# Reordered routing of the last batch at the start of the expert phase, on VectorE and TensorE

A Trainium2 kernel in raw Bass, reviewed for correctness before it was run.

## The reference

~~~python
import numpy as np
import jax
import jax.numpy as jnp
def _softmax(x, axis=-1):
    return jax.nn.softmax(x, axis=axis)
def _gelu(x):
    return jax.nn.gelu(x, approximate=True)
def _silu(x):
    return jax.nn.silu(x)
def _sigmoid(x):
    return jax.nn.sigmoid(x)
def _layernorm(x, axis=-1, eps=1e-05):
    m = jnp.mean(x, axis=axis, keepdims=True)
    v = jnp.var(x, axis=axis, keepdims=True)
    return (x - m) / jnp.sqrt(v + eps)
def _scatter_add(tgt, idx, src, axis=0):
    return tgt.at[idx].add(src)
def _segment_sum(src, seg, n):
    return jax.ops.segment_sum(src, seg, n)
kernel_name = 'mk_flamingo_gated_d1_seqx_r4_95759a'
def setup_inputs(seed: int=0):
    np.random.seed(seed)
    _w = jnp.asarray
    def _rec_inputs():
        import jax
        import jax.numpy as jnp
        _rk = jax.random.key(seed)
        x = 7.22e-05 + 1 * jax.random.normal(jax.random.fold_in(_rk, 1), (16, 128, 512), jnp.float32)
        _lenS = 128 - jax.random.randint(jax.random.fold_in(_rk, 7), (16,), 0, max(1, 128 // 4) + 1, jnp.int32)
        _lenS2 = 128 - jax.random.randint(jax.random.fold_in(_rk, 8), (16,), 0, max(1, 128 // 4) + 1, jnp.int32)
        _ctx_2048P = jax.random.normal(jax.random.fold_in(_rk, 11), (16, 16, 512), jnp.float32)
        _ctx_2048c = jax.random.dirichlet(jax.random.fold_in(_rk, 511), 0.3 * jnp.ones((16,), jnp.float32), (16, 128))
        _ctx_2048t = jnp.einsum('bsk,bkd->bsd', _ctx_2048c, _ctx_2048P)
        _ctx_2048t = _ctx_2048t * jax.lax.rsqrt(jnp.mean(jnp.square(_ctx_2048t)) + 1e-12) * 0.953939
        ctx_2048 = 4.13588e-05 + 0.999923 * (_ctx_2048t + 0.3 * jax.random.normal(jax.random.fold_in(_rk, 611), (16, 128, 512), jnp.float32))
        _g = jax.random.normal(jax.random.fold_in(_rk, 9001), (2, 1), jnp.float32)
        _g = jnp.sign(_g) * jnp.maximum(jnp.abs(_g), 1.0) + (_g == 0) * 1.0
        g_xattn = _g[0]
        g_ffn = _g[1]
        return (x, ctx_2048, g_xattn, g_ffn)
    x, ctx_2048, g_xattn, g_ffn = _rec_inputs()
    def _L0_xattn_setup():
        import jax, jax.numpy as jnp
        import numpy as np
        N_HEAD = 8
        key = jax.random.key(seed)
        k1, k2, k3 = jax.random.split(key, 3)
        b, d, m = (4, 256, 512)
        c, n = (256, 512)
        q = jax.random.normal(k1, (b, d, m), dtype=jnp.float32)
        k = jax.random.normal(k2, (d // d * b, d, n), dtype=jnp.float32).reshape(b, d, n)
        v = jax.random.normal(k3, (b, c, n), dtype=jnp.float32)
        return {'q': q, 'k': k, 'v': v}
    _L0_xattn_all = _L0_xattn_setup()
    _L0_xattn_in = {k: v for k, v in _L0_xattn_all.items() if k in ()}
    del _L0_xattn_all
    def _L0_ffn_setup():
        import jax, jax.numpy as jnp
        import numpy as np
        B, S, H, E = (4, 512, 512, 8)
        key = jax.random.key(seed)
        k_x, k_wg, k_w, k_b = jax.random.split(key, 4)
        x = jax.random.normal(k_x, (B, S, H), dtype=jnp.float32)
        wg = jax.random.normal(k_wg, (H, E), dtype=jnp.float32) * (1.0 / np.sqrt(H))
        W = jax.random.normal(k_w, (E, H, H), dtype=jnp.float32) * (1.0 / np.sqrt(H))
        b = jax.random.normal(k_b, (E, H), dtype=jnp.float32) * 0.01
        return {'x': x, 'wg': wg, 'W': W, 'b': b}
    _L0_ffn_all = _L0_ffn_setup()
    _L0_ffn_in = {k: v for k, v in _L0_ffn_all.items() if k in ('wg', 'W', 'b')}
    del _L0_ffn_all
    return {'x': x, 'ctx_2048': ctx_2048, 'g_xattn': g_xattn, 'g_ffn': g_ffn, 'L0_ffn_wg': _L0_ffn_in['wg'], 'L0_ffn_W': _L0_ffn_in['W'], 'L0_ffn_b': _L0_ffn_in['b']}
def reference(x, ctx_2048, g_xattn, g_ffn, L0_ffn_wg, L0_ffn_W, L0_ffn_b):
    import jax
    import jax.numpy as jnp
    def _L0_xattn_ref(q, k, v):
        import jax, jax.numpy as jnp
        import numpy as np
        N_HEAD = 8
        b, d, m = q.shape
        c = v.shape[1]
        h = N_HEAD
        qh = q.reshape(b * h, d // h, m)
        kh = k.reshape(b * h, d // h, -1)
        vh = v.reshape(b * h, c // h, -1)
        scale = 1.0 / jnp.sqrt(jnp.asarray(d // h, dtype=q.dtype))
        qk = jnp.einsum('bdm,bdn->bmn', qh, kh) * scale
        sm = jax.nn.softmax(qk, axis=-1)
        ret = jnp.einsum('bmn,bcn->bcm', sm, vh)
        return ret.reshape(b, c, m)
    def _L0_ffn_ref(x, wg, W, b):
        import jax, jax.numpy as jnp
        import numpy as np
        B, S, H, E = (4, 512, 512, 8)
        Bv, Sv, Hv = x.shape
        Ev = W.shape[0]
        xt = x.reshape(-1, Hv)
        logits = xt @ wg
        probs = jax.nn.softmax(logits, axis=-1)
        idx = jnp.argmax(probs, axis=-1)
        gate = jnp.take_along_axis(probs, idx[:, None], axis=1)
        onehot = jax.nn.one_hot(idx, Ev, dtype=x.dtype)
        expert_out = jnp.einsum('nh,eoh->neo', xt, W) + b[None, :, :]
        combine = onehot * gate
        out = jnp.einsum('ne,neo->no', combine, expert_out)
        return out.reshape(Bv, Sv, Hv)
    x = x + jnp.tanh(g_xattn[0]) * _L0_xattn_ref(_layernorm(x, axis=-1), ctx_2048, ctx_2048)
    x = x + jnp.tanh(g_ffn[0]) * _L0_ffn_ref(_layernorm(x, axis=-1), L0_ffn_wg, L0_ffn_W, L0_ffn_b)
    return x
_drawn_inputs = setup_inputs
def setup_inputs(seed=0):
    import zlib
    import numpy as np
    out = dict(_drawn_inputs(seed))
    spreads = {}
    factors = {'L0_ffn_b': 8.0}
    for name, (base, spread) in spreads.items():
        noise = np.random.default_rng([zlib.crc32(name.encode()), seed]).standard_normal(out[name].shape)
        drawn = base * np.exp(spread * noise) if base else spread * noise
        out[name] = jnp.asarray(drawn.astype(out[name].dtype))
    for name, factor in factors.items():
        out[name] = (out[name] * factor).astype(out[name].dtype)
    return out
~~~

## The kernel before

This version passed the check below.

Parts that the change does not touch are left out, as marked.

~~~python
import concourse.bass as bass
from concourse import mybir
from contextlib import ExitStack
F32, BF16, I32, U32 = mybir.dt.float32, mybir.dt.bfloat16, mybir.dt.int32, mybir.dt.uint32
ALU = mybir.AluOpType
ACT = mybir.ActivationFunctionType
AX = mybir.AxisListType
NB, ROWS, DM = 16, 128, 512
NH, DH = 8, 16
NG, NJ = 2, 4
NC = DM // 128
STEPS = NG * NC
NP = 3
TERMS = 6
KS = TERMS * DH
KA = 128
EPS = 1e-5
NE = 8
NT = NB * ROWS
CAP = NT
NSLOT = NT // 128 + NE - 1
EARLY = -(-((NB - 2) * ROWS - 127 * NE) // 128)
NONE = 2 * NT
REC = 2 * DM + 4
NREC = 4
RING_FIRST, RING_BATCH = 33, 34
DVE_BATCH, POOL_BATCH = 15, 15
class Batch:
# ... lines 29 to 31 left out
    def known(self, b):
        return isinstance(self.b, int) and self.b == b
    def plus(self, n):
        return Batch(self.i, self.p + n) if n >= 0 else Batch(self.i - 1, self.p + n + 2)
class Chain:
    def __init__(self, eng, sem):
# ... lines 38 to 48 left out
class Turns:
    def __init__(self, base):
        self.base = base
        self.odd = base if isinstance(base, int) else RING_FIRST
    def at(self, n):
        return self.base + n
# ... lines 55 to 60 left out
def build(nc, x_rows, x_perm, k_perm, v_t, w_t, wg_t, bias, g_attn, g_ffn, out):
    ctx = ExitStack()
    with ctx:
        def sb(name, shape, dt=F32):
            return ctx.enter_context(nc.sbuf_tensor(name, shape, dt))
        def sem(name):
            return ctx.enter_context(nc.semaphore(name))
        parts_dram = nc.dram_tensor("parts_dram", [NB, 2, NP, ROWS, DM], BF16, kind="Internal").ap()
        recs_dram = nc.dram_tensor("recs_dram", [NT, REC], F32, kind="Internal").ap()
        table_dram = nc.dram_tensor("table_dram", [NE * CAP, 1], I32, kind="Internal").ap()
# ... lines 71 to 134 left out
        bias_sb = stack_words[:, 0:NE * DM].rearrange("p (e n) -> p e n", e=NE)
        y_out = [stack_words[:, (NE + r) * DM:(NE + r + 1) * DM] for r in range(NREC)]
        recs_in = [prep[:, r * REC:(r + 1) * REC] for r in range(3)]
        recs_in.append(sb("rec_buf", [128, REC])[:])
# ... lines 139 to 154 left out
        ps_scores = ctx.enter_context(nc.psum_tensor("ps_scores", [128, 2, 2, DM], F32))
        ps_ring = ctx.enter_context(nc.psum_tensor("ps_ring", [128, 2, DM], F32))
        ps_pv = ctx.enter_context(nc.psum_tensor("ps_pv", [128, NG, DM], F32))
# ... lines 158 to 193 left out
        slots_ready, expert_ready = sem("slots_ready"), sem("expert_ready")
        tokens_in, tokens_f, cols_ready = sem("tokens_in"), sem("tokens_f"), sem("cols_ready")
        rec_in = [sem(f"rec_in{r}") for r in range(NREC)]
        f_xt_full, f_xt_ready = sem("f_xt_full"), sem("f_xt_ready")
        y_full, y_read, y_ready = sem("y_full"), sem("y_read"), sem("y_ready")
        y_stored = [sem(f"y_stored{r}") for r in range(NREC)]
        STACK_CONSTS, VALUE_CONSTS = 3, 4
        DVE_CONSTS = 17
        POOL_CONSTS = 13
# ... lines 203 to 205 left out
        def rounds(eng, emit, after_first=None):
            for n in range(2):
                emit(Batch(n // 2, n % 2), n > 0, False, True, True)
            start = after_first() if after_first else None
            with eng.Fori(1, 6) as i:
                for p in range(2):
                    B = Batch(i, p)
                    if start is not None:
                        start[0].base, start[0].n = (i - 1) * (2 * start[2]) + (start[1] + p * start[2]), 0
                    emit(B, True, True, True, True)
                    if start is not None:
                        assert start[0].n == start[2], (start[0].n, start[2])
            if start is not None:
                start[0].base, start[0].n = start[1] + 10 * start[2], 0
            for n in range(12, NB):
                emit(Batch(n // 2, n % 2), True, True, n + 1 < NB, n + 3 < NB)
        @block.sync
        def _(sp):
# ... lines 224 to 240 left out
            def load_stack(B, g):
# ... lines 242 to 252 left out
                for first, n in ((0, 3), (3, 2), (5, 1)):
                    sp.dma_start(k_stack[first * DH:(first + n) * DH, B.p, g].rearrange("p j m -> p (j m)"),
                                 mine[1, g, 0:n].rearrange("t c m -> (t c) m")).then_inc(stack_in[B.p][g], 16)
                if B.known(0) and g == 0:
                    sp.wait_ge(pads_in, 16)
                sp.dma_start(q_stack[KS:KS + NP, B.p, g].rearrange("p j m -> p (j m)"),
# ... lines 259 to 314 left out
        def _(pool):
# ... lines 316 to 386 left out
            def split_maxima(B, g):
                if g == 1:
                    pool.wait_ge(ring_free, ring_of(B).at(1 if B.known(NB - 1) else 2))
                else:
                    pool.wait_ge(ring_free, start_turns.at(18) if B.known(0) else ring_of(B.plus(-1)).at(19))
                stand_alone(pool)
                chain.add(nc.gpsimd.tensor_copy(shift_parts[:, g, 0], shift[:, g]))
# ... lines 394 to 402 left out
            def store_tokens(B):
                pool.wait_ge(dest_ready, B.b + 1)
                stand_alone(pool)
                if isinstance(B.b, int) and B.b == 0:
                    pool.wait_ge(table_set, 16)
                pool.indirect_dma_start(table_dram, bass.IndirectOffsetOnAxis(ap=dest_i[:, 0:1], axis=0),
                                        token_i[:], None).then_inc(table_out, 16)
            def read_slots(first, slots, batches):
                pool.wait_ge(slots_ready, 1 if first == 0 else 2)
                pool.wait_ge(table_out, 16 * batches)
                pool.indirect_dma_start(slot_tokens[0:slots], None, table_blocks,
                                        bass.IndirectOffsetOnAxis(ap=slot_block[0:slots, 0:1], axis=0),
                                        bounds_check=NE * CAP // 128 - 1, oob_is_err=False).then_inc(tokens_in, 16)
            def gather(s, r):
                stored = (NB - 2 if s < EARLY else NB) * ROWS
                pool.indirect_dma_start(recs_in[r], None, recs_dram[0:stored],
                                        bass.IndirectOffsetOnAxis(ap=token_cols[:, s:s + 1], axis=0),
                                        bounds_check=stored - 1, oob_is_err=False).then_inc(rec_in[r], 16)
            def scatter(s, r):
                pool.wait_ge(y_ready, s + 1)
                pool.indirect_dma_start(out, bass.IndirectOffsetOnAxis(ap=token_cols[:, s:s + 1], axis=0),
                                        y_out[r], None,
                                        bounds_check=NT - 1, oob_is_err=False).then_inc(y_stored[r], 16)
            for n in range(3):
                B = Batch(n // 2, n % 2)
# ... lines 428 to 434 left out
            def emit(B, prev, prev2, nxt, prep):
# ... lines 436 to 444 left out
                if prev:
                    rstd2(B.plus(-1))
                if prev2 and not B.known(NB - 1):
                    store_tokens(B.plus(-2))
                if B.known(NB - 1):
                    read_slots(0, EARLY, NB - 2)
                    pool.wait_ge(rec_out[1], 16 * (NB // 2 - 1))
                    pool.wait_ge(cols_ready, 1)
                    for r in range(NREC):
                        gather(r, r)
                if nxt:
# ... lines 456 to 464 left out
            for s in range(NSLOT):
                if s == 2:
                    store_tokens(last)
                if s == 3:
                    read_slots(EARLY, NSLOT - EARLY, NB)
                scatter(s, s % NREC)
                if s + NREC == EARLY:
                    pool.wait_ge(cols_ready, 2)
                    for p in range(2):
                        pool.wait_ge(rec_out[p], 16 * NB // 2)
                if s + NREC < NSLOT:
                    gather(s + NREC, s % NREC)
            for r in range(NREC):
                pool.wait_ge(y_stored[r], 16 * len(range(r, NSLOT, NREC)))
        @block.scalar
        def _(act):
# ... lines 481 to 519 left out
            for n in range(3):
                B = Batch(n // 2, n % 2)
# ... lines 522 to 526 left out
            def emit(B, prev, prev2, nxt, prep):
                for k in range(STEPS):
                    exps(B, k)
                    if k == 1 and prev:
                        read_high(B.plus(-1))
                    if k == 1 and prep:
                        norm1(B.plus(3))
                    if k == 2 and prev2:
                        sum_gate(B.plus(-2))
                    if k == 2 and prep:
                        cast_high(B.plus(3), 1)
                        cast_high(B.plus(3), 0)
                    if k == 3 and prep:
                        cast_mid(B.plus(3))
                    if k == (5 if B.known(NB - 1) else 4) and prev:
                        norm2(B.plus(-1))
                    if k == 5:
                        read_low(B)
                    if k == 7 and prev:
                        take_rows(B.plus(-1))
            rounds(act, emit)
# ... lines 548 to 565 left out
        def _(dve):
# ... lines 567 to 573 left out
            steps += [lambda: nc.vector.tensor_scalar(high_half[:], low_half[:], -1.0, 1.0, ALU.mult, ALU.add),
# ... lines 575 to 578 left out
                      lambda: nc.vector.memset(up_to[:], 0.0)]
            steps += [lambda: nc.vector.tensor_scalar(low_gate[:], low_half[:], gates[:, 2:3], None, ALU.mult),
                      lambda: nc.vector.tensor_scalar(high_gate[:], high_half[:], gates[:, 2:3], None, ALU.mult)]
            assert len(first_steps) == VALUE_CONSTS and len(first_steps + steps) == DVE_CONSTS
            def set_constants(steps, first):
                for n, step in enumerate(steps):
                    step().then_inc(dve_const, 1)
                    dve.wait_ge(dve_const, first + n + 1)
            def maximum(u, n, k, c):
                g, j = divmod(k, NJ)
                dve.wait_ge(ring_full, u.at(n + 1))
                nc.vector.tensor_reduce(neg_max[:, g, j, c:c + 1], ps_ring[:, u.slot(n)], AX.X, ALU.max,
                                        negate=True).then_inc(ring_free, 1)
            def take_maxima(B, u, n, g):
                dve.wait_ge(ring_full, u.at(n + 1))
                wait(dve, shift_in[g], B.b * 48)
                nc.vector.tensor_copy(shift[:, g], ps_ring[0:NJ * NC, u.slot(n), 0:128]).then_inc(ring_free, 1)
            def stats1(B):
                dve.wait_ge(xk_in, B.b * 32 + 32)
# ... lines 598 to 602 left out
            def turn_sums(B, g):
                if g == 0:
                    dve.wait_ge(low_read, B.b + 1)
                else:
                    dve.wait_ge(pv_done, B.b * STEPS + STEPS)
                nc.vector.transpose(den_turned[:, g], ps_pv[:, g]).then_inc((low_turned, high_turned)[g], 1)
            def invert_sums(B, g):
                dve.wait_ge((low_turned, high_turned)[g], B.b + 1)
                at = DH if g == 0 else 0
                chain.add(nc.vector.reciprocal(recip[:, g], den_turned[:, g].rearrange("p (t c) -> p t c", c=32)[:, :, at]))
            def spread_sums(g):
                chain.settle()
                to = 0 if g == 0 else DH
                chain.add(nc.vector.tensor_copy(recip_turned[:].rearrange("p (t c) -> p t c", c=32)[:, :, to:to + DH],
                                                recip[:, g].unsqueeze(2).to_broadcast([128, DM // 32, DH])))
# ... lines 618 to 635 left out
            def find_expert(B):
                chain.settle()
                nc.vector.tensor_scalar(neg_top[:], top[:, 0:1], -1.0, None, ALU.mult).then_inc(top_ready, 1)
                chain.add(nc.vector.max_index(top_at[:], top[:], logits[:]))
            def expert_number(B):
                chain.settle()
                chain.add(nc.vector.tensor_copy(top_f[:], top_at[:, 0:1]))
            def mark_expert(B):
                chain.settle()
                nc.vector.tensor_scalar(onehot[:], expert_iota[:], top_f[:], None, ALU.is_equal).then_inc(onehot_ready, 1)
            def take_ranks(B, bank):
                dve.wait_ge(ranks_full, B.b + 1)
# ... lines 648 to 662 left out
            def next_tokens(B):
                chain.settle()
                nc.vector.tensor_scalar(token_f[:], token_f[:], float(ROWS), None, ALU.add).then_inc(dest_ready, 1)
            def invert_gate(B):
                dve.wait_ge(gate_summed, B.b + 1)
                chain.add(nc.vector.reciprocal(gate_inv[:], gate_sum[:]))
            def store_gate(B):
                chain.settle()
                nc.vector.tensor_scalar(rec[:, B.p, 2 * DM:2 * DM + 1], gate_inv[:], gates[:, 3:4], None,
                                        ALU.mult).then_inc(gate_ready, 1)
            def find_slots(early):
                dve.wait_ge(ranks_taken, NB - 2 if early else NB)
                steps = [
                    lambda: nc.vector.scalar_tensor_tensor(counts_n[:], expert_iota[:], -float(CAP), count[:], ALU.mult,
                                                           ALU.add)]
                if early:
                    steps += [lambda: nc.vector.tensor_scalar(counts_n[:], counts_n[:], -127.0, None, ALU.add)]
                steps += [
                    lambda: nc.vector.tensor_tensor(fill[:], counts_n[:].unsqueeze(2).to_broadcast([128, NE, NB]),
# ... lines 682 to 685 left out
                steps += [
                    lambda: nc.vector.tensor_tensor(tri[:], up_to[:],
                                                    tiles[:].unsqueeze(1).to_broadcast([128, NE, NE]), ALU.mult),
                    lambda: nc.vector.reduce_sum(ends[:], tri[:], AX.X),
                    lambda: nc.vector.tensor_scalar(passed[:], ends[:], slot_iota[:], None, ALU.is_le),
                    lambda: nc.vector.reduce_sum(slot_f[:, 0:1], passed[:], AX.X),
                    lambda: nc.vector.tensor_scalar(slot_f[:, 2:3], slot_f[:, 0:1], float(NE - 1), None, ALU.min),
                    lambda: nc.vector.tensor_tensor(skip[:], taken[:, 1:NE + 1], taken[:, 0:NE], ALU.subtract),
                    lambda: nc.vector.tensor_tensor(skip[:], skip[:], tiles[:], ALU.subtract),
                    lambda: nc.vector.tensor_scalar(skip[:], skip[:], float(CAP // 128), None, ALU.add),
                    lambda: nc.vector.tensor_tensor(skip[:], skip[:], passed[:], ALU.mult),
                    lambda: nc.vector.reduce_sum(slot_f[:, 1:2], skip[:], AX.X),
# ... lines 698 to 711 left out
            def take_experts(first, slots, value):
                dve.wait_ge(experts_full, value)
                nc.vector.tensor_copy(slot_expert[0:1, first:first + slots],
                                      ps_ring[0:1, 0, 0:slots]).then_inc(expert_ready, 1)
            def tokens_to_float(value):
                dve.wait_ge(tokens_in, 16 * value)
                nc.vector.tensor_copy(slot_tokens_f[:], slot_tokens[:]).then_inc(tokens_f, 1)
            def take_columns(first, slots, value):
                dve.wait_ge(tokens_full, value)
                nc.vector.tensor_copy(token_cols[:, first:first + slots], ps_ring[:, 1, 0:slots]).then_inc(cols_ready, 1)
            def empty_slots():
                dve.wait_ge(cols_ready, 1)
                chain.add(nc.vector.memset(slot_tokens_f[:], float(NONE)))
                chain.settle()
                chain.add(nc.vector.tensor_copy(slot_tokens[:], slot_tokens_f[:]))
            def combine(s, i, r):
                e = nc.vector.value_load(slot_expert[0:1, bass.ds(s, 1)],
                                         min_val=0, max_val=NE - 1)
# ... lines 730 to 760 left out
                take_ranks(B, bank)
                mask_places(B)
                sum_places(B)
                number_tokens(B)
                next_tokens(B)
            def emit(B, prev, prev2, nxt, prep):
                u, n = ring_of(B), 0
                for k in range(STEPS):
                    for c in range(NC):
                        at = k, c
                        if nxt:
                            maximum(u, n, k, c)
                            n += 1
                        if at == (0, 0):
                            take_maxima(B, u, n, 1)
                            n += 1
                        if at == (NC, 0) and nxt:
                            take_maxima(B.plus(1), u, n, 0)
                            n += 1
                        if prep and at == (0, 2):
                            stats1(B.plus(3))
                        if prep and at == (0, 3):
                            mean1(B.plus(3))
                        if prev2:
                            routed = B.plus(-2)
                            if at == (1, 0):
                                take_logits(routed)
                            if at == (1, 1):
                                find_top(routed)
                            if at == (1, 2):
                                find_expert(routed)
                            if at == (1, 3):
                                expert_number(routed)
                            if at == (2, 0):
                                mark_expert(routed)
                            if at == (2, 3):
                                invert_gate(routed)
                            if at == (3, 0):
                                store_gate(routed)
                            if B.known(NB - 1):
                                if at == (2, 0):
                                    place_tokens(routed, ps_ring[:, 0])
                                    find_slots(True)
                            else:
                                if at == (3, 0):
                                    take_ranks(routed, ranks_bank)
                                if at == (3, 1):
                                    mask_places(routed)
                                if at == (3, 2):
                                    sum_places(routed)
                                if at == (3, 3):
                                    number_tokens(routed)
                                if at == (4, 1):
                                    next_tokens(routed)
                        if prev:
                            attended = B.plus(-1)
                            if at == (0, 3):
                                turn_sums(attended, 1)
                            if at == (1, 0):
                                invert_sums(attended, 1)
                            if at == (1, 1):
                                spread_sums(1)
                            if at == (1, 2):
                                turn_back(attended)
                            if at == (3, 2):
                                stats2(attended)
                            if at == (3, 3):
                                mean2(attended)
                        if at == (6, 2):
                            turn_sums(B, 0)
                        if B.known(NB - 1) and at == (6, 2):
                            tokens_to_float(1)
                        if at == (7, 1):
                            invert_sums(B, 0)
                        if at == (7, 2):
                            spread_sums(0)
                        if B.known(NB - 1) and at == (7, 2):
                            take_experts(0, EARLY, 1)
                            take_columns(0, EARLY, 1)
                            empty_slots()
            rounds(dve, emit, lambda: (chain, chain.n, DVE_BATCH))
            def choose(B):
                take_logits(B)
                find_top(B)
                find_expert(B)
                expert_number(B)
                mark_expert(B)
            def add_attention(B):
                dve.wait_ge(high_read, B.b + 1)
                chain.add(nc.vector.tensor_tensor(num[:], low_num[:], high_num[:], ALU.add))
                chain.settle()
                dve.wait_ge(recip_ready, B.b + 1)
                dve.wait_ge(x_loaded, B.b * 16 + 16)
                dve.wait_ge(rec_out[B.p], B.i * 16)
                chain.add(nc.vector.tensor_tensor(num[:], num[:], den[:], ALU.mult))
                chain.settle()
                chain.add(nc.vector.tensor_tensor(rec[:, B.p, DM:2 * DM], num[:], x_in[:], ALU.add))
                chain.settle()
                chain.add(nc.vector.bn_stats(st2[:], rec[:, B.p, DM:2 * DM]))
            last = Batch(7, 1)
            turn_sums(last, 1)
            invert_sums(last, 1)
            spread_sums(1)
            turn_back(last)
            choose(last.plus(-1))
            add_attention(last)
            mean2(last)
            place_tokens(last.plus(-1), ps_ring[:, 0])
            invert_gate(last.plus(-1))
            store_gate(last.plus(-1))
            dve.wait_ge(bias_in, 16)
            dve.wait_ge(expert_ready, 1)
            combine(0, 0, 0)
            combine(1, 0, 1)
            choose(last)
            place_tokens(last, ps_ring[:, 1])
            combine(2, 0, 2)
            invert_gate(last)
            store_gate(last)
            find_slots(False)
            combine(3, 0, 3)
            tokens_to_float(2)
            combine(4, 1, 0)
            take_experts(EARLY, NSLOT - EARLY, 2)
            take_columns(EARLY, NSLOT - EARLY, 2)
            for s in range(5, 2 * NREC):
                combine(s, s // NREC, s % NREC)
            dve.wait_ge(expert_ready, 2)
            with dve.Fori(2, NSLOT // NREC) as i:
                for r in range(NREC):
                    combine(i * NREC + r, i, r)
            for s in range(NSLOT // NREC * NREC, NSLOT):
                combine(s, s // NREC, s % NREC)
        @block.tensor
        def _(pe):
            def scores_for_max(B, u, n, k, chunks=range(NC)):
                g, j = divmod(k, NJ)
                if j == 0 and 0 in chunks:
                    pe.wait_ge(stack_in[B.p][g], B.i * (16 * 7) + 16 * 7)
                for c in chunks:
                    wait(pe, ring_free, u.free(n + c))
                    nc.tensor.matmul(ps_ring[:, u.slot(n + c)], q_stack[0:KA, B.p, g, j, c * 128:(c + 1) * 128],
                                     k_stack[0:KA, B.p, g, j], start=True, stop=True).then_inc(ring_full, 1)
            def turn_maxima(B, u, n, g):
                pe.wait_ge(ring_free, u.free(max(n, 1)))
                nc.tensor.transpose(ps_ring[0:NJ * NC, u.slot(n), 0:128], neg_max[:, g].rearrange("p j c -> p (j c)"),
                                    identity[:]).then_inc(ring_full, 1)
            def scores(B, k, jp):
                g, c = divmod(k, NC)
                if c == 0 and jp == 0:
                    pe.wait_ge(shift_in[g], B.b * 48 + 48)
                wait(pe, exp_done, B.b * (2 * STEPS) + (2 * k + jp - 1))
                for j in (2 * jp, 2 * jp + 1):
                    last = nc.tensor.matmul(ps_scores[:, jp, j % 2], k_stack[0:KA, B.p, g, j, c * 128:(c + 1) * 128],
                                            q_stack[0:KA, B.p, g, j], start=True, stop=True)
                last.then_inc(scores_ready, 1)
            def values(B, k):
                g, c = divmod(k, NC)
                pe.wait_ge(exp_done, B.b * (2 * STEPS) + (2 * k + 2))
                if k == 0:
                    pe.wait_ge(v_ready, B.b + 1)
                if c == 0:
                    wait(pe, (low_turned, high_read)[g], B.b)
                    if not isinstance(B.b, int) or B.b > 1:
                        pe.wait_ge((logits_taken, ranks_taken)[g], B.b - 1)
                for j in range(NJ):
                    last = nc.tensor.matmul(ps_pv[32 * j:32 * j + 32, g], v_ones[:, B.p, c, g, j], probs[:, k % 2, j],
                                            start=c == 0, stop=c == NC - 1)
                last.then_inc(pv_done, 1)
            def turn_rows(B):
                pe.wait_ge(xn2_ready, B.b + 1)
                pe.wait_ge(low_turned, B.b + (1 if B.known(NB - 1) else 2))
                for c in range(NC):
                    last = nc.tensor.transpose(rows_bank[:, c * 128:(c + 1) * 128], rec[:, B.p, c * 128:(c + 1) * 128],
                                               identity[:])
                last.then_inc(rows_full, 1)
            def route(B):
                pe.wait_ge(rows_taken, B.b + 1)
                for c in range(NC):
                    last = nc.tensor.matmul(rows_bank[:, 0:NE], xt[:, c], wg_sb[:, c], start=c == 0, stop=c == NC - 1)
                last.then_inc(logits_full, 1)
            def rank(B, bank):
                pe.wait_ge(onehot_ready, B.b + 1)
                for m, left in enumerate((earlier, ones_bf)):
                    last = nc.tensor.matmul(bank[:, m * NE:(m + 1) * NE], left[:], onehot[:], start=True, stop=True)
                last.then_inc(ranks_full, 1)
            def turn_experts(slots, value):
                pe.wait_ge(slots_ready, value)
                nc.tensor.transpose(ps_ring[0:1, 0, 0:128], slot_f[:, 2:3], identity[:]).then_inc(experts_full, 1)
            def turn_tokens(slots, value):
                pe.wait_ge(tokens_f, value)
                nc.tensor.transpose(ps_ring[:, 1, 0:32], slot_tokens_f[:], identity[0:32, 0:32]).then_inc(tokens_full, 1)
            pe.wait_ge(pool_const, POOL_CONSTS)
            pe.wait_ge(dve_const, STACK_CONSTS)
            pe.wait_ge(consts_in, 16 * 3)
            n = 0
            for k in range(STEPS):
                for c in range(NC):
                    scores_for_max(Batch(0, 0), start_turns, n - c, k, (c,))
                    n += 1
                    if (k, c) == (NC, 0):
                        turn_maxima(Batch(0, 0), start_turns, n, 0)
                        n += 1
            def emit(B, prev, prev2, nxt, prep):
                u, n = ring_of(B), 0
                for k in range(STEPS):
                    scores(B, k, 0)
                    if nxt:
                        scores_for_max(B.plus(1), u, n, k, (0,))
                        n += 1
                    if k == 0:
                        turn_maxima(B, u, n, 1)
                        n += 1
                    if k == NC and nxt:
                        turn_maxima(B.plus(1), u, n, 0)
                        n += 1
                    scores(B, k, 1)
                    if nxt:
                        scores_for_max(B.plus(1), u, n - 1, k, (1, 2))
                        n += 2
                    if k > 0:
                        values(B, k - 1)
                    elif prev:
                        values(B.plus(-1), STEPS - 1)
                    if k == 1 and B.known(NB - 1):
                        rank(B.plus(-2), ps_ring[:, 0])
                    if k == 2 and prev2 and not B.known(NB - 1):
                        pe.wait_ge(high_read, B.b)
                        rank(B.plus(-2), ranks_bank)
                    if k == 7 and prev:
                        turn_rows(B.plus(-1))
                    if k == 6 and B.known(NB - 1):
                        turn_experts(EARLY, 1)
                        turn_tokens(EARLY, 1)
                    if nxt:
                        scores_for_max(B.plus(1), u, n - 3, k, (3,))
                        n += 1
                    if k == 0 and prev2:
                        route(B.plus(-2))
            pe.wait_ge(dve_const, DVE_CONSTS)
            rounds(pe, emit)
            def turn_slot(s, i, r):
                pe.wait_ge(rec_in[r], i * 16 + 16)
                wait(pe, f_xt_ready, s - 1)
                for c in range(NC):
                    last = nc.tensor.transpose(ps_xt[:, r % 2, c * 128:(c + 1) * 128], recs_in[r][:, c * 128:(c + 1) * 128],
                                               identity[:])
                last.then_inc(f_xt_full, 1)
            def expert(s, r):
                e = nc.tensor.value_load(slot_expert[0:1, bass.ds(s, 1)],
                                         min_val=0, max_val=NE - 1)
                pe.wait_ge(f_xt_ready, s + 1)
                wait(pe, y_read, s - 1)
                for c in range(NC):
                    last = nc.tensor.matmul(ps_y[:, r % 2], f_xt[:, r % 2, c],
                                            w_sb[:, c, bass.ds(e, 1)].rearrange("p o n -> p (o n)"),
                                            start=c == 0, stop=c == NC - 1)
                last.then_inc(y_full, 1)
            last = Batch(7, 1)
            route(last.plus(-1))
            values(last, STEPS - 1)
            pe.wait_ge(expert_ready, 1)
            pe.wait_ge(w_loaded, 16 * NB)
            turn_slot(0, 0, 0)
            for s in range(2 * NREC - 1):
                if s == 2:
                    turn_rows(last)
                turn_slot(s + 1, (s + 1) // NREC, (s + 1) % NREC)
                if s == 2:
                    route(last)
                if s == EARLY - 1:
                    pe.wait_ge(expert_ready, 2)
                expert(s, s % NREC)
                if s == 0:
                    rank(last.plus(-1), ps_ring[:, 0])
                if s == 2:
                    pe.wait_ge(cols_ready, 1)
                    rank(last, ps_ring[:, 1])
                if s == 4:
                    pe.wait_ge(ranks_taken, NB)
                    turn_experts(NSLOT - EARLY, 2)
                    turn_tokens(NSLOT - EARLY, 2)
            turn_slot(2 * NREC, 2, 0)
            expert(2 * NREC - 1, NREC - 1)
            with pe.Fori(2, (NSLOT - 1) // NREC) as i:
                for r in range(NREC):
                    turn_slot(i * NREC + (r + 1), i + (r + 1) // NREC, (r + 1) % NREC)
                    expert(i * NREC + r, r)
            for s in range((NSLOT - 1) // NREC * NREC, NSLOT):
                if s + 1 < NSLOT:
                    turn_slot(s + 1, (s + 1) // NREC, (s + 1) % NREC)
                expert(s, s % NREC)
def kernel(x, ctx_2048, g_xattn, g_ffn, L0_ffn_wg, L0_ffn_W, L0_ffn_b):
    import numpy as np
    import concourse.bacc as bacc
    from concourse import mybir as mb
    from concourse.bass_utils import run_bass_kernel_spmd as run
    x = np.ascontiguousarray(x)
    c = np.ascontiguousarray(ctx_2048)
    def feature_first(a):
        return a.reshape(NB, NJ, NG, DH, DM).transpose(0, 3, 2, 1, 4).reshape(NB, ROWS, DM)
    arrays = {
        "x_rows": x,
        "x_perm": feature_first(x),
        "k_perm": feature_first(c),
        "v_t": c.reshape(NB, NJ, NG, DH, NC, 128).transpose(0, 5, 4, 2, 1, 3).reshape(NB, 128, DM),
        "w_t": np.asarray(L0_ffn_W).transpose(2, 0, 1).reshape(NC, 128, NE * DM).transpose(1, 0, 2)
               .reshape(128, NB, NC * NE * DM // NB).transpose(1, 0, 2),
        "wg_t": np.asarray(L0_ffn_wg).reshape(NC, 128, NE).transpose(1, 0, 2).reshape(128, NC * NE),
        "bias": np.asarray(L0_ffn_b).reshape(NE * DM),
        "g_attn": np.asarray(g_xattn).reshape(1),
        "g_ffn": np.asarray(g_ffn).reshape(1),
    }
    arrays = {name: np.ascontiguousarray(a) for name, a in arrays.items()}
    nc = bacc.Bacc("TRN2", target_bir_lowering=False, num_devices=1)
    args = {name: nc.dram_tensor(name, a.shape, mb.dt.from_np(a.dtype), kind="ExternalInput").ap()
            for name, a in arrays.items()}
    out = nc.dram_tensor("out", [NT, DM], F32, kind="ExternalOutput").ap()
    build(nc, out=out, **args)
    r = run(nc, [arrays], core_ids=[0])
    return r.results[0]["out"].reshape(NB, ROWS, DM)
~~~

## The change

The last batch's routing sits on the path to the late slots, so the change moves it earlier among the first expert slots. TensorE ranks the last batch's tokens halfway through slot 2's expert matmuls instead of after them. VectorE finishes the last batch's gate straight after choosing its experts, so the record can be stored sooner. VectorE also takes the late slots' expert numbers and token columns before combining slot 4, so the gather of slot 7 can start sooner.

~~~diff
--- before.py
+++ after.py
@@ -872,18 +872,18 @@
             dve.wait_ge(expert_ready, 1)
             combine(0, 0, 0)
             combine(1, 0, 1)
             choose(last)
+            invert_gate(last)
+            store_gate(last)
             place_tokens(last, ps_ring[:, 1])
             combine(2, 0, 2)
-            invert_gate(last)
-            store_gate(last)
             find_slots(False)
             combine(3, 0, 3)
             tokens_to_float(2)
-            combine(4, 1, 0)
             take_experts(EARLY, NSLOT - EARLY, 2)
             take_columns(EARLY, NSLOT - EARLY, 2)
+            combine(4, 1, 0)
             for s in range(5, 2 * NREC):
                 combine(s, s // NREC, s % NREC)
             dve.wait_ge(expert_ready, 2)
             with dve.Fori(2, NSLOT // NREC) as i:
@@ -1005,14 +1005,16 @@
                 for c in range(NC):
                     last = nc.tensor.transpose(ps_xt[:, r % 2, c * 128:(c + 1) * 128], recs_in[r][:, c * 128:(c + 1) * 128],
                                                identity[:])
                 last.then_inc(f_xt_full, 1)
-            def expert(s, r):
+            def expert(s, r, halfway=None):
                 e = nc.tensor.value_load(slot_expert[0:1, bass.ds(s, 1)],
                                          min_val=0, max_val=NE - 1)
                 pe.wait_ge(f_xt_ready, s + 1)
                 wait(pe, y_read, s - 1)
                 for c in range(NC):
+                    if c == NC // 2 and halfway:
+                        halfway()
                     last = nc.tensor.matmul(ps_y[:, r % 2], f_xt[:, r % 2, c],
                                             w_sb[:, c, bass.ds(e, 1)].rearrange("p o n -> p (o n)"),
                                             start=c == 0, stop=c == NC - 1)
                 last.then_inc(y_full, 1)
@@ -1020,8 +1022,11 @@
             route(last.plus(-1))
             values(last, STEPS - 1)
             pe.wait_ge(expert_ready, 1)
             pe.wait_ge(w_loaded, 16 * NB)
+            def rank_last():
+                pe.wait_ge(cols_ready, 1)
+                rank(last, ps_ring[:, 1])
             turn_slot(0, 0, 0)
             for s in range(2 * NREC - 1):
                 if s == 2:
                     turn_rows(last)
@@ -1029,14 +1034,11 @@
                 if s == 2:
                     route(last)
                 if s == EARLY - 1:
                     pe.wait_ge(expert_ready, 2)
-                expert(s, s % NREC)
+                expert(s, s % NREC, rank_last if s == 2 else None)
                 if s == 0:
                     rank(last.plus(-1), ps_ring[:, 0])
-                if s == 2:
-                    pe.wait_ge(cols_ready, 1)
-                    rank(last, ps_ring[:, 1])
                 if s == 4:
                     pe.wait_ge(ranks_taken, NB)
                     turn_experts(NSLOT - EARLY, 2)
                     turn_tokens(NSLOT - EARLY, 2)
~~~

## The check

The check is the build for the chip, then a run in the instruction-level simulator with its race detector on. The run must end, and the outputs must be finite and agree with the reference within bounds. The ways it can end:

A. it passes
B. a data race: two accesses to the same memory (SBUF, PSUM or DRAM) that nothing orders, a PSUM bank conflict among them
C. a semaphore race: a wait that different increments can meet, or an increment or clear that is not ordered with a wait and can change what the wait sees
D. deadlock or hang: instructions wait on each other for ever, whether the build finds the cycle, the simulator stops, or the run times out
E. NaN or inf turns up in an output or on the way
F. wrong values: finite, but they differ from the reference by more than the check allows
G. a read of memory that was never written or still holds another tile's data, or an access out of bounds
H. the build refuses the kernel: no space, an operand or instruction that the hardware rules do not allow, or a check of the builder such as low-precision accumulation
I. the chip stops the program with an error

## The review, before the run

The constants are NC = 4, NSLOT = 23, NREC = 4 and EARLY = ceil(776/128) = 7. Slots 0–6 are early and slots 7–22 are late.

**Rank inside an open accumulation.** `halfway()` runs at c == 2, between the second and third matmul into `ps_y[:, 0]`.
- `rank` writes `ps_ring[:, 1]` with `start=True`. The PSUM page of the Trainium skill says `first_mm` clears bits only in its own bank and quadrants.
- The definition of `ps_y` is left out. The ring already carries ranks, expert numbers and tokens between experts, so `ps_y` must lie elsewhere, most likely in `ps_scores`.
- `values` already keeps `ps_pv` groups open across other matmuls, so interleaving is not new.
- `last` in `rank_last` is the enclosing `Batch(7, 1)`. The `last` inside `expert` is local, so `y_full` still sits on the c = 3 matmul.
- The register `e` is not touched by `rank`.

**Waits inside expert(2).** `cols_ready` ≥ 1 was met in the last round by `take_columns(0, EARLY, 1)`, which also frees ring bank 1.
- `onehot_ready` ≥ 16 comes from `choose(last)`. It needs combine(1), hence expert(1), and `route(last)`. Both precede expert(2) on TensorE.
- VectorE does not need `y_full` 3 before `choose(last)`, so there is no cycle.

**Gate moved before `place_tokens(last)` and combine(2).** `invert_gate(last)` waits for `gate_summed` ≥ 16 from ScalarE, whose tail is not shown. This is the place that deserves the least trust.
- ScalarE's sum needs only the logits and `top_ready`, both from `choose(last)`.
- Suppose ScalarE copies slots into `f_xt` first. Slot 4's copy needs `turn_slot(4)`, after expert(2), and gather(4), after scatter(0). Slot 5's needs expert(3)'s place in the order and gather(5). Neither needs combine(2).
- Only slot 6's copy would close a cycle. `turn_slot(6)` follows expert(4), which waits for `y_read` ≥ 3 from combine(2). gather(6) also follows `store_tokens(last)`, which waits for `place_tokens(last)`.
- The old order stopped VectorE before combine(3) and would have tolerated slot 6's copy. A gate sum placed that late is improbable.
- `gate_inv` is reused only after `store_gate(last.plus(-1))` on the same engine. `store_gate` still settles the chain after the reciprocal.
- `gate_ready` still ends at 16.

**find_slots directly after combine(2).** It loses the settle in `store_gate` but keeps `ranks_taken` ≥ 16. The early call already runs straight after `place_tokens`, and the settles inside `place_tokens(last)` cover the older work of the chain, so nothing relied on that settle.

**take_experts and take_columns before combine(4).** Both wait for value 2, produced on TensorE after expert(4).
- expert(4) needs `y_read` ≥ 3 (combine(2)), gather(4), and gather(5) for the preceding `turn_slot(5)`. None needs combine(4).
- `turn_experts` needs `slots_ready` 2. `turn_tokens` needs `tokens_f` 2, from `tokens_to_float(2)`.
- `tokens_to_float(2)` needs `tokens_in` 32. Pool issues that read at s == 3, before scatter(3) and after scatter(2), so `y_ready` 3 suffices. No cycle.

**Buffers.**
- `slot_expert[7:23]` is written while TensorE may load entry 5 and VectorE later loads entry 4. These are disjoint.
- combine(7) reads entry 7 before VectorE's own wait on `expert_ready` 2. combine(6) waits for expert(6), and TensorE waited for `expert_ready` 2 before that, so the read is still ordered.
- `token_cols[:, 7:23]` is disjoint from the columns the early gathers and scatters use. Of these, scatter(3) was unordered with it before too.
- gather(7) can now start earlier into `recs_in[3]`. It follows scatter(3), so `y_ready` 4 covers combine(3) and `turn_slot(3)`. It also waits for both `rec_out` totals.
- Ring banks 0 and 1 are rewritten by the second transposes only after `ranks_taken` ≥ 16.

**Counts and numerics.** Each moved call still runs once, so totals are unchanged: `ranks_full` 16, `cols_ready` 2, `expert_ready` 2. One engine raises each of these. Shapes, dtypes and arithmetic are the same, and no new memory is read.

Chances: A 0.90, B 0.03, C 0.01, D 0.03, E 0.005, F 0.01, G 0.005, H 0.005, I 0.005.

Forecast: A

## The result

The version passed the check.

## Which parts matter

Each of these was run through the same check:

- the change without its part at lines 876 to 879 (from `place_tokens(last, ps_ring[:, 1])`) of the kernel before: passed the check
- the change without its part at lines 1033 to 1038 (from `expert(s, s % NREC)`) of the kernel before: passed the check

## Why

The change moves existing calls and adds none. Each moved call still runs once, so every semaphore ends at the same total. What could break is the order of waits inside one engine, and the state of PSUM while a sum is open.

**Rank inside expert(2).** TensorE runs `turn_rows(last)`, `turn_slot(3, …)` and `route(last)` at s == 2, then the first two matmuls of `expert(2, …)`, then `rank_last`.
- `rank` waits for `onehot_ready` 16, raised by `choose(last)`. On VectorE that call follows `combine(1, 0, 1)`. It needs the logits of `route(last)` and, through combine(1), the end of expert(1). All of that comes earlier on TensorE.
- The slip: passing `rank_last` at s == 1 (not run). TensorE would stop inside expert(1), with expert(1)'s `y_full` increment and `route(last)` still ahead of it. VectorE would stop in combine(1), ahead of `choose(last)`. Neither could move.

**The open sum.** The rank matmuls use `start=True` into `ps_ring[:, 1]` while `ps_y[:, 0]` has two of its four terms.
- The written bits are cleared only in the bank addressed. The declared tensors take all eight banks: `ps_scores` four, `ps_ring` two, `ps_pv` two. So `ps_y` must alias one of them, and its definition is left out.
- Had it shared ring bank 1, the third matmul could overwrite instead of add. The full version passed on values, and so did the version that ranks after expert(2). The interleaving therefore does no harm in the simulator.
- `pe.wait_ge(cols_ready, 1)` moved together with the rank. It keeps the write to ring bank 1 behind the `take_columns(0, EARLY, 1)` read.
- `rank_last` sits outside `expert`, so its `last` is `Batch(7, 1)`. Written inline in `expert`, `last` would name a matmul result (not run).

**The gate before combine(2).** `invert_gate(last)` waits for `gate_summed` 16 from ScalarE.
- The danger the review feared was a gate sum placed behind a copy of slot 6 on ScalarE, whose tail is left out. That copy needs `turn_slot(6)`, which follows expert(4) on TensorE. expert(4) waits for `y_read` 3, and combine(2) stands after the gate on VectorE.
- The kernel before would have hung on that order too. There `turn_slot(6)` also followed `turn_tokens(NSLOT - EARLY, 2)` on TensorE, which waits for `tokens_f` 2, and `tokens_to_float(2)` stood after the gate on VectorE. Its pass had already ruled that order out.
- The full run ended, so ScalarE's order does not close that ring. The run with the gate left after combine(2) also passed. Either place works.

**take_experts and take_columns before combine(4).** They wait for value 2, which TensorE produces after expert(4).
- expert(4) needs `wait(pe, y_read, s - 1)`, that is 3, met by combines 0 to 2 if each raises it once.
- The `turn_slot(5)` before it needs gather(5), which follows scatter(1).
- Pool's `read_slots(EARLY, …)` stands at s == 3 before scatter(3), so of the combines it needs combine(2) at most. It also waits for `slots_ready` 2 and all of `table_out`. These come from `find_slots(False)` (its raise is in the left-out lines) and, through `store_tokens(last)`, from `place_tokens(last)`, and both stand before the takes on VectorE.
- Nothing in this chain needs combine(4). The slip would be to move the takes ahead of combine(2): VectorE would wait for a transpose behind expert(4), and expert(4) for the combine(2) behind that wait (not run).

**Reuse of tables and banks.** `pe.wait_ge(ranks_taken, NB)` still stands before the second transposes into ring banks 0 and 1. The takes write entries 7 to 22 of `slot_expert` and `token_cols`, disjoint from the early slots. gather(7) may start sooner, but it still follows scatter(3) and both `rec_out` totals on Pool.

**Not settled.** The order in ScalarE's tail and the body of `combine` are left out, so the counts there are inferred. The combine(4) move was never run alone. No run shows whether any time was saved.

## On a chip

The skill's PSUM page says the chip does not guard the written bits: a `first_mm` that clears another group's bits gives wrong numbers and no error. The rank inside expert(2)'s open sum therefore still wants a comparison with the reference on a chip, although the code gives no sign of a shared bank. Nothing shown gives the gain in time there.

## The review in hindsight

The forecast was right. The deciding step traced the late takes back: "expert(4) needs `y_read` ≥ 3 (combine(2))", followed by "None needs combine(4)". That placed expert(4)'s last dependency on VectorE ahead of the new position of the wait. The same method cleared `onehot_ready` inside expert(2).

The review named the gate before combine(2) as the place of least trust and worked out a ScalarE order that would deadlock. The run with that part left out and the full run both passed, so no fault lay there. One step was wrong: the old order would not "have tolerated slot 6's copy". In it `turn_slot(6)` stood behind `turn_tokens(NSLOT - EARLY, 2)`, which needs `tokens_to_float(2)`, and that came after the gate on VectorE. The pass of the kernel before therefore already answered this doubt.

One step was right but brief. "`ps_y` must lie elsewhere, most likely in `ps_scores`" rested on earlier use of the ring between experts. That use is good evidence: in the kernel before, `rank(last, ps_ring[:, 1])` ran after expert(2) had filled `ps_y[:, 0]` and, through `place_tokens(last)`, before combine(2), so a shared bank would have spoiled those sums. Counting the eight declared banks adds that `ps_y` must alias one of the three tensors.

## What to carry to other kernels

When a wait moves earlier on one engine, trace its producer back through every engine and check that no step in that chain needs an instruction now standing behind the wait. When other matmuls with `start=True` are put inside an open accumulation, check that their banks or their quadrants differ from the open one's, because a `start=True` clears the written bits of the whole bank in the quadrants it writes. Move the wait that guards the target bank together with the matmul.
